# A change to a kernel

A Trainium2 kernel in raw Bass. Each change is traced through the code before it is run; then its result is given, and at the end why.

## The kernel

This version passes the check below. Parts that the changes do not touch are left out, as marked.

~~~python
import concourse.bass as bass
from concourse import mybir
from contextlib import ExitStack
def xattn_moe_ffn_kernel(nc, x, ctx, w_q, w_kv, w_c, nw, nb, wg, inter_w, inter_b, output_w, output_b,
                         res_inter_w, res_inter_b, res_output_w, res_output_b, res_coef, out):
    f32 = mybir.dt.float32
    f32r = mybir.dt.float32r
    bf16 = mybir.dt.bfloat16
    f16 = mybir.dt.float16
    u32 = mybir.dt.uint32
    ALU = mybir.AluOpType
    ACT = mybir.ActivationFunctionType
    AX = mybir.AxisListType.X
    P = 128
    NBATCH, L, D = x.shape
    S = NBATCH * L
    DH = w_kv.shape[1] // 2
    NH = D // DH
    E, _, F = inter_w.shape
    KC = D // P
    FC = F // P
    T = 2
    UT = T * P
    U = S // UT
    CAP = -(-S // E)
    assert CAP == UT and L == P and KC == 2
    N = U + E
    REP = 6
    QPART = (0, 0, 0, 1, 1, 2)
    KPART = (0, 1, 2, 0, 1, 0)
    KS = REP * DH
    VW = 3 * DH + 1
    NG = E + 2
    SCALE = float(DH) ** -0.5
    ROW = D + 2
    R_RES, R_NW, R_NB = E * FC, E * FC + FC, E * FC + FC + KC
    NVEC = R_NB + KC
    x_v = x.rearrange("(u t) p d -> u p t d", t=T)
    ctx_v = ctx.rearrange("(u t) p d -> u p t d", t=T)
    out_v = out.rearrange("(b p) d -> b p d", p=P)
    dram_q = nc.dram_tensor("dram_q", [2, 3, D, UT], bf16).ap()
    disp = nc.dram_tensor("dispatched", [E * CAP + S, ROW], f32).ap()
    plan = [("small", 0), ("ln1", 0), ("wload", 0)]
    def front(u):
        return [("xn", u), ("tr", u), ("qkv", u), ("vt", u), ("stack", u)]
    def scores(u):
        return [("A", u, 0), ("A", u, 1), ("M", u)]
    def back(u):
        return [("B", u, 0), ("B", u, 1), ("PV", u, 0), ("PV", u, 1), ("oT", u), ("proj", u), ("ln2", u)]
    def gate(u):
        return [("cT", u), ("lg", u), ("lgT", u), ("loc", u)]
    def mlp(n):
        return [("up", n, c) for c in range(FC // 2)]
    def down(n):
        return [("down", n, t) for t in range(T)]
    def split(j):
        return [("wsplit", j)] + ([("wload", j + 1)] if j + 1 < 2 * E + 2 else [])
    def merge(main, extra):
        merged, done = [], 0
        for i, step in enumerate(main):
            merged.append(step)
            upto = (i + 1) * len(extra) // len(main)
            merged += extra[done:upto]
            done = upto
        return merged
    plan += front(0) + [("ln1", 1)] + scores(0) + front(1) + split(0) + split(1)
    for u in range(U):
        attention = back(u)
        if u + 1 < U:
            attention += scores(u + 1)
        attention += gate(u)
        if u + 2 < U:
            attention += front(u + 2)
        plan += merge(attention, (mlp(u - 1) if u >= 1 else []) + (down(u - 2) if u >= 2 else []))
    plan += split(2)
    for n in range(U - 1, N):
        if n >= U:
            plan += [("ein", n - U)]
        plan += merge(mlp(n), down(n - 1))
        if n - U + 1 < E:
            j = 2 * (n - U + 1) + 2
            plan += (split(j) if j > 2 else []) + split(j + 1)
    plan += down(N - 1)
    plan += [("end", 0)]
    with ExitStack() as ex:
        def sb(name, shape, dt, stack=ex):
            return stack.enter_context(nc.sbuf_tensor(name, shape, dt))
        ident = sb("ident", [P, P], f32)
        tri = sb("tri", [P, P], bf16)
        ones = sb("ones", [P, P], bf16)
        past = sb("past", [P, NBATCH], f32)
# ... lines 92 to 114 left out
        slot = sb("slot", [P, NBATCH], u32)
        core = sb("core", [P, 2, T, ROW], f32)
        t32 = sb("t32", [P, KC, UT], f32)
        xin_hi = sb("xin_hi", [P, 2, KC, UT], f32r)
        xin_lo = sb("xin_lo", [P, 2, KC, UT], f32r)
        h32 = sb("h32", [P, 2, 2, UT], f32)
        h_hi = sb("h_hi", [P, 2, FC, UT], f32r)
        h_lo = sb("h_lo", [P, 2, FC, UT], f32r)
        dtmp = sb("dtmp", [P, 2, D], f32)
        raw = sb("raw", [P, 2048], f32)
        w1r_hi = sb("w1r_hi", [P, KC, F], f32r)
        w1r_lo = sb("w1r_lo", [P, KC, F], f32r)
        w2r_hi = sb("w2r_hi", [P, FC, D], f32r)
        w2r_lo = sb("w2r_lo", [P, FC, D], f32r)
        wg_raw = sb("wg_raw", [P, KC, NG], f32)
        wg_hi = sb("wg_hi", [P, KC, NG], f32r)
        wg_lo = sb("wg_lo", [P, KC, NG], f32r)
        lgs = sb("lgs", [NG, UT], f32)
        gmax = sb("gmax", [P, T, 2], f32)
# ... lines 134 to 138 left out
        before = sb("before", [P, T, E], bf16)
# ... lines 140 to 151 left out
        xn = sb("xn", [P, T, D], f32, att)
# ... lines 153 to 176 left out
        p_hi = sb("p_hi", [P, 2, NH, P], f16, att)
        p_lo = sb("p_lo", [P, 2, NH, P], f16, att)
        p32 = sb("p32", [P, 2, 4, P], f32, att)
        o_sum = sb("o_sum", [P, NH, DH], f32, att)
        o_rec = sb("o_rec", [P, NH], f32, att)
        o_rows = sb("o_rows", [P, T, D], f32, att)
        oT_hi = sb("oT_hi", [P, KC, UT], f32r, att)
        oT_lo = sb("oT_lo", [P, KC, UT], f32r, att)
        att.close()
        w1e_hi = sb("w1e_hi", [P, KC, F], f32r)
        w1e_lo = sb("w1e_lo", [P, KC, F], f32r)
        w2e_hi = sb("w2e_hi", [P, FC, D], f32r)
        w2e_lo = sb("w2e_lo", [P, FC, D], f32r)
        drow = sb("drow", [P, 2, T, ROW], f32)
        rowid = sb("rowid", [P, 2, T], u32)
        accg = sb("accg", [P, 2, T, D], f32)
        yrow = sb("yrow", [P, 2, D], f32)
        W1 = [(w1r_hi, w1r_lo), (w1e_hi, w1e_lo)]
        W2 = [(w2r_hi, w2r_lo), (w2e_hi, w2e_lo)]
        def wset(n):
            return 0 if n < U else (n - U + 1) % 2
        bank = [ex.enter_context(nc.psum_tensor(f"bank{i}", [P, 512], f32)) for i in range(4)]
        pv = ex.enter_context(nc.psum_tensor("pv", [P, NH, 64], f32))
        ubank = [ex.enter_context(nc.psum_tensor(f"ubank{i}", [P, 2, UT], f32)) for i in range(2)]
        mbank, sbank = bank[0:2], bank[2:4]
        sems = {}
        def sem(name):
            if name not in sems:
                sems[name] = ex.enter_context(nc.semaphore(name))
            return sems[name]
        FREED = {
# ... lines 208 to 216 left out
        USES = {"small": ["vec"], "tr": ["ctxT", "xT"], "qkv": ["q", "kv"], "vt": ["v"], "M": ["M"], "oT": ["oT"],
# ... lines 218 to 229 left out
        def _(sp):
            def small(_):
                sp.dma_start(xs[:, 0:T, :], x_v[0]).then_inc(sem("x_in0"), 16)
                sp.dma_start(ctxs[:, :, :], ctx_v[0]).then_inc(sem("ctx_in"), 16)
# ... lines 234 to 251 left out
                for b in range(E // 2):
                    sp.dma_start(disp[b * 2 * CAP:(b + 1) * 2 * CAP, :].rearrange("(t p) d -> p t d", p=P),
                                 zrow[:, :, :]).then_inc(sem("disp_zero"), 16)
                sp.dma_start(out[S:S + 2 * CAP, :].rearrange("(t p) d -> p t d", p=P), zrow[:, :, 0:D])\
                  .then_inc(sem("acc_out"), 16)
            def ctx_load(u):
                sp.wait_ge(sem("ctxT_done"), u)
                sp.dma_start(ctxs[:, :, :], ctx_v[u]).then_inc(sem("ctx_in"), 16)
            def wload(j):
                if j >= 1:
                    sp.wait_ge(sem("w_lo"), j)
                e = j // 2 - 1
                src1 = res_inter_w if j < 2 else inter_w[e]
                src2 = res_output_w if j < 2 else output_w[e]
                if j % 2 == 0:
                    sp.dma_start(raw[:, :].rearrange("p (k f) -> p k f", k=KC),
                                 src1.rearrange("(k p) f -> p k f", p=P)).then_inc(sem("raw_in"), 16)
                else:
                    sp.dma_start(raw[:, :].rearrange("p (c d) -> p c d", c=FC),
                                 src2.rearrange("(c p) d -> p c d", p=P)).then_inc(sem("raw_in"), 16)
            def stack(u):
                r = u % 2
                sp.wait_ge(sem("q_parts"), u + 1)
                if u >= 2:
                    sp.wait_ge(sem(f"stack_in{r}"), 12 * 16 * (u // 2))
                sp.dma_start(dram_q[r].rearrange("a (m p) t -> p a m t", p=P), qpart[:, :, :, :])\
                  .then_inc(sem("q_spill"), 16)
                sp.wait_ge(sem("k_parts"), u + 1)
                if u >= 2:
                    sp.wait_ge(sem("b_done"), 8 * (u - 1))
                for i, part in enumerate(KPART):
                    sp.dma_start(kstack[i * DH:(i + 1) * DH, r, :], kpart[:, part, :])\
                      .then_inc(sem(f"stack_in{r}"), 16)
                sp.wait_ge(sem("q_spill"), 16 * (u + 1))
                for i, part in enumerate(QPART):
                    sp.dma_start(qstack[i * DH:(i + 1) * DH, r, :, :],
                                 dram_q[r, part].rearrange("(h d) t -> d h t", d=DH))\
                      .then_inc(sem(f"stack_in{r}"), 16)
            def maxima(u):
                sp.wait_ge(sem("m_split"), u + 1)
                for b in range(T):
                    for part in range(2):
                        sp.dma_start(qstack[KS + part:KS + part + 1, u % 2, :, b * P:(b + 1) * P],
                                     nmax[b * NH:(b + 1) * NH, part, :]).then_inc(sem(f"m_in{u % 2}"), 16)
            def expert_in(e):
                if e == 0:
                    for r in range(2):
                        sp.wait_ge(sem(f"disp_in{r}"), 16 * T * U // 2)
                if e >= 2:
                    sp.wait_ge(sem("down_read"), T * (U + e - 1))
                sp.dma_start(outb[:, e % 2, :], output_b[e].partition_broadcast(P)).then_inc(sem(f"outb_in{e % 2}"), 16)
                sp.dma_start(drow[:, e % 2, :, :], disp[e * CAP:(e + 1) * CAP, :].rearrange("(t p) d -> p t d", p=P))\
                  .then_inc(sem(f"drow_in{e % 2}"), 16)
            def down(n, t):
                if n < U:
                    sp.wait_ge(sem("acc_ready"), T * n + t + 1)
                    sp.dma_start(out_v[T * n + t], xs[:, T * n + t, :]).then_inc(sem("acc_out"), 16)
            def end(_):
                sp.wait_ge(sem("acc_out"), 16 * (NBATCH + 1))
# ... lines 311 to 329 left out
        def _(pool):
            steps = [0]
            def own(ins):
                steps[0] += 1
                ins.then_inc(sem("pool_step"), 1)
                pool.wait_ge(sem("pool_step"), steps[0])
            def small(_):
                own(pool.memset(ident[:, :], 0.0))
                pool.affine_select(out=ident[:, :], in_=ident[:, :], compare_op=ALU.not_equal, fill=1.0, base=0,
# ... lines 339 to 354 left out
                pool.memset(zrow[:, :, D + 1], 0.0).then_inc(sem("zrow_ready"), 1)
            def ln1(part):
                a, b = (0, T) if part == 0 else (T, NBATCH)
                pool.wait_ge(sem("mhalf_ready"), 1)
                pool.wait_ge(sem("ln1_var"), part + 1)
                pool.tensor_tensor(rs1[:, a:b], va1[:, a:b], mhalf[:, a:b], ALU.pow).then_inc(sem("ln1_rs"), 1)
            def ln2(u):
                c = slice(T * u, T * u + T)
                pool.wait_ge(sem("ln2_var"), u + 1)
                own(pool.tensor_tensor(y1[:, c], va2[:, c], mhalf[:, c], ALU.pow))
                own(pool.tensor_tensor(ysq[:, c], y1[:, c], y1[:, c], ALU.mult))
                own(pool.tensor_tensor(ysq[:, c], ysq[:, c], mv2[:, c, 1], ALU.mult))
                own(pool.tensor_scalar(vr2[:, c], ysq[:, c], 1e-12, None, ALU.add))
                own(pool.tensor_tensor(y2[:, c], vr2[:, c], mhalf[:, c], ALU.pow))
                pool.tensor_scalar(oneplus[:, c], y1[:, c], 1.0, None, ALU.add).then_inc(sem("ln2_done"), 1)
                pool.tensor_tensor(mrs[:, c], y1[:, c], mv2[:, c, 0], ALU.mult).then_inc(sem("ln2_done"), 1)
                pool.tensor_tensor(cscale[:, c], y1[:, c], y2[:, c], ALU.mult).then_inc(sem("ln2_done"), 1)
            def wsplit(j):
                w = wset(0 if j < 2 else U + j // 2 - 1)
                hi, lo = (W1 if j % 2 == 0 else W2)[w]
                hi = hi[:, :, :].rearrange("p a b -> p (a b)")
                lo = lo[:, :, :].rearrange("p a b -> p (a b)")
                for q in range(4):
                    c = slice(512 * q, 512 * q + 512)
                    pool.wait_ge(sem("w_hi"), 4 * j + q + 1)
                    ins = pool.tensor_tensor(lo[:, c], raw[:, c], hi[:, c].bitcast(f32), ALU.subtract)
                ins.then_inc(sem("w_lo"), 1)
            def scatter(u):
                pool.wait_ge(sem("slot_ready"), u + 1)
                if u == 0:
                    pool.wait_ge(sem("disp_zero"), 16 * (E // 2))
                for t in range(T):
                    i = T * u + t
                    pool.indirect_dma_start(out=disp[:, :], in_=core[:, u % 2, t, :], in_offset=None,
                                            out_offset=bass.IndirectOffsetOnAxis(ap=slot[:, i:i + 1], axis=0))\
                        .then_inc(sem(f"disp_in{u % 2}"), 16)
            def expert_in(e):
                pool.wait_ge(sem("rowid_ready"), e + 1)
                if e == 0:
                    pool.wait_ge(sem("acc_out"), 16 * (NBATCH + 1))
                if e >= 2:
                    pool.wait_ge(sem("y_ready"), T * (e - 1))
                    for t in range(T):
                        pool.wait_ge(sem(f"y_out{t}"), 16 * (e - 1))
                for t in range(T):
                    pool.indirect_dma_start(out=accg[:, e % 2, t, :], in_=out[:, :], out_offset=None,
                                            in_offset=bass.IndirectOffsetOnAxis(ap=rowid[:, e % 2, t:t + 1], axis=0))\
                        .then_inc(sem(f"accg_in{e % 2}"), 16)
            def down(n, t):
                e = n - U
                if e < 0:
                    return
                pool.wait_ge(sem("y_ready"), T * e + t + 1)
                pool.indirect_dma_start(out=out[:, :], in_=yrow[:, t, :], in_offset=None,
                                        out_offset=bass.IndirectOffsetOnAxis(ap=rowid[:, e % 2, t:t + 1], axis=0))\
                    .then_inc(sem(f"y_out{t}"), 16)
            def end(_):
                for t in range(T):
                    pool.wait_ge(sem(f"y_out{t}"), 16 * E)
            for step in plan:
                kind, k = step[0], step[1:]
                if kind == "small":
                    small(*k)
                elif kind == "ln1":
                    ln1(*k)
                elif kind == "ln2":
                    ln2(*k)
                elif kind == "wsplit":
                    wsplit(*k)
                elif kind == "loc":
                    scatter(*k)
                elif kind == "ein":
                    expert_in(*k)
                elif kind == "down":
                    down(*k)
                elif kind == "end":
                    end(*k)
        @block.tensor
        def _(pe):
            def claim(*key):
                held_before = before_it[key]
                if held_before is not None:
                    name, value = FREED[held_before[0]]
                    pe.wait_ge(sem(name), value(*held_before[1:]))
                return mbank[place[key]]
            def transposes(dst, src, done):
                for kc in range(KC):
                    for t in range(T):
                        o = kc * UT + t * P
                        last = nc.tensor.transpose(dst[:, o:o + P], src[:, t, kc * P:(kc + 1) * P], ident[:, :])
                last.then_inc(sem(done), 1)
            def product3(dst, w_hi, w_lo, v_hi, v_lo):
                n = len(w_hi)
                for kc in range(n):
                    nc.tensor.matmul(dst, w_hi[kc], v_hi[kc], start=(kc == 0), stop=False)
                    nc.tensor.matmul(dst, w_hi[kc], v_lo[kc], start=False, stop=False)
                    last = nc.tensor.matmul(dst, w_lo[kc], v_hi[kc], start=False, stop=(kc == n - 1))
                return last
            def chunks(a, cols=slice(None)):
                return [a[:, kc, cols] for kc in range(KC)]
            def small(_):
                pe.wait_ge(sem("ident_ready"), 1)
                pe.wait_ge(sem("vec_in"), 64)
                b = claim("vec", 0)
                nc.tensor.transpose(b[:, 0:NVEC], vrow[0:NVEC, :], ident[0:NVEC, 0:NVEC]).then_inc(sem("vec_done"), 1)
            def tr(u):
                pe.wait_ge(sem("ctx_in"), 16 * (u + 1))
                transposes(claim("ctxT", u), ctxs, "ctxT_done")
                pe.wait_ge(sem("xn_ready"), u + 1)
                transposes(claim("xT", u), xn, "xT_done")
            def qkv(u):
                if u == 0:
                    pe.wait_ge(sem("smallw_lo"), 4)
                b = claim("q", u)
                pe.wait_ge(sem("x_split"), u + 1)
                for m in range(KC):
                    c = slice(m * P, (m + 1) * P)
# ... lines 472 to 474 left out
                b = claim("kv", u)
                pe.wait_ge(sem("ctx_split"), u + 1)
                product3(b[0:64, 0:UT], chunks(wkv_hi), chunks(wkv_lo), chunks(cT_hi), chunks(cT_lo))\
                    .then_inc(sem("kv_done"), 1)
            def vt(u):
                b = claim("v", u)
                pe.wait_ge(sem("vT_ready"), u + 1)
                for t in range(T):
                    last = nc.tensor.transpose(b[:, 32 * t:32 * t + 32], vT[32:64, t * P:(t + 1) * P],
                                               ident[32:64, 32:64])
                last.then_inc(sem("v_done"), 1)
            def score_max(u, b):
                r = u % 2
                if b == 0:
                    pe.wait_ge(sem(f"stack_in{r}"), 12 * 16 * (u // 2 + 1))
                for g in range(4):
                    i = 8 * u + 4 * b + g
                    s_free(i, u, "A")
                    for h in range(4):
                        last = nc.tensor.matmul(s_bank(i, u, "A")[:, h * P:(h + 1) * P],
                                                qstack[0:KS, r, 4 * g + h, b * P:(b + 1) * P],
                                                kstack[0:KS, r, b * P:(b + 1) * P], start=True, stop=True)
                    last.then_inc(sem("a_done"), 1)
            def s_bank(i, u, kind):
                return sbank[i % 2]
            def s_free(i, u, kind):
                prev = s_prev[(kind, i)]
                if prev is not None:
                    pe.wait_ge(sem("a_read" if prev[0] == "A" else "b_exp"), prev[1] + 1)
            def max_rows(u):
                b = claim("M", u)
                pe.wait_ge(sem("a_read"), 8 * (u + 1))
                nc.tensor.transpose(b[0:T * NH, 0:P], smax[:, :], ident[:, :]).then_inc(sem("m_done"), 1)
            def scores_T(u, b):
                r = u % 2
                if b == 0:
                    pe.wait_ge(sem(f"m_in{r}"), 4 * 16 * (u // 2 + 1))
                for g in range(4):
                    i = 8 * u + 4 * b + g
                    s_free(i, u, "B")
                    nc.tensor.matmul(s_bank(i, u, "B")[:, :], kstack[:, r, b * P:(b + 1) * P],
                                     qstack[:, r, 4 * g:4 * g + 4, b * P:(b + 1) * P], start=True, stop=True)\
                        .then_inc(sem("b_done"), 1)
            def weigh(u, b):
                i = T * u + b
                pe.wait_ge(sem("v_parts"), u + 1)
                pe.wait_ge(sem("p_lo"), 4 * (i + 1))
                if i >= 1:
                    pe.wait_ge(sem("o_ready"), i)
                for h in range(NH):
                    nc.tensor.matmul(pv[:, h, 0:VW], p_hi[:, i % 2, h, :], vparts[:, u % 2, b, :],
                                     start=True, stop=False)
                    last = nc.tensor.matmul(pv[:, h, 0:VW], p_lo[:, i % 2, h, :], vparts[:, u % 2, b, :],
                                            start=False, stop=True)
                last.then_inc(sem("pv_done"), 1)
            def oT(u):
                b = claim("oT", u)
                pe.wait_ge(sem("o_ready"), T * (u + 1))
                transposes(b, o_rows, "oT_done")
            def proj(u):
                b = claim("proj", u)
                pe.wait_ge(sem("oT_split"), u + 1)
                for t in range(T):
                    c = slice(t * P, (t + 1) * P)
                    last = product3(b[:, t * D:(t + 1) * D], chunks(oT_hi, c), chunks(oT_lo, c),
                                    chunks(wc_hi), chunks(wc_lo))
                last.then_inc(sem("proj_done"), 1)
            def cT(u):
                b = claim("cT", u)
                pe.wait_ge(sem("core_ready"), u + 1)
                transposes(b, core[:, u % 2, :, 0:D], "cT_done")
            def lg(u):
                b = claim("lg", u)
                pe.wait_ge(sem("xin_lo"), u + 1)
                product3(b[0:NG, 0:UT], chunks(wg_hi), chunks(wg_lo), chunks(xin_hi[:, u % 2, :, :]),
                         chunks(xin_lo[:, u % 2, :, :])).then_inc(sem("lg_done"), 1)
            def lgT(u):
                b = claim("lgT", u)
                pe.wait_ge(sem("lg_copied"), u + 1)
                for t in range(T):
                    last = nc.tensor.transpose(b[:, t * NG:(t + 1) * NG], lgs[0:NG, t * P:(t + 1) * P],
                                               ident[0:NG, 0:NG])
                last.then_inc(sem("lgT_done"), 1)
            def loc(u):
                b = claim("loc", u)
                if u == 0:
                    pe.wait_ge(sem("route_const"), 6)
                pe.wait_ge(sem("onehot_ready"), u + 1)
                for t in range(T):
                    o = b[:, t * E:(t + 1) * E]
                    nc.tensor.matmul(o, tri[:, :], onehot[:, t, :], start=True, stop=False)
                    last = nc.tensor.matmul(o, ones[:, :], before[:, t, :], start=False, stop=True)
                last.then_inc(sem("loc_done"), 1)
            def ein(e):
                b = claim("cT", U + e)
                pe.wait_ge(sem(f"drow_in{e % 2}"), 16 * (e // 2 + 1))
                transposes(b, drow[:, e % 2, :, 0:D], "cT_done")
            def up(n, c2):
                i = (FC // 2) * n + c2
                w_hi, w_lo = W1[wset(n)]
                if c2 == 0:
                    pe.wait_ge(sem("xin_lo"), n + 1)
                    pe.wait_ge(sem("w_lo"), 1 if n < U else 2 * (n - U) + 3)
                if i >= 2:
                    pe.wait_ge(sem("gelu_done"), 2 * (i - 1))
                v_hi, v_lo = chunks(xin_hi[:, n % 2, :, :]), chunks(xin_lo[:, n % 2, :, :])
                for j in range(2):
                    c = slice((2 * c2 + j) * P, (2 * c2 + j + 1) * P)
                    last = product3(ubank[i % 2][:, j, :], chunks(w_hi, c), chunks(w_lo, c), v_hi, v_lo)
                last.then_inc(sem("up_done"), 1)
            def down(n, t):
                b = claim("down", n, t)
                w_hi, w_lo = W2[wset(n)]
                if t == 0:
                    pe.wait_ge(sem("h_lo"), (FC // 2) * (n + 1))
                    pe.wait_ge(sem("w_lo"), 2 if n < U else 2 * (n - U) + 4)
                c = slice(t * P, (t + 1) * P)
                product3(b[:, 0:D], [h_hi[:, n % 2, f, c] for f in range(FC)],
                         [h_lo[:, n % 2, f, c] for f in range(FC)],
                         [w_hi[:, f, :] for f in range(FC)], [w_lo[:, f, :] for f in range(FC)])\
                    .then_inc(sem("down_done"), 1)
            s_prev, s_order = {}, []
            for step in plan:
                if step[0] in ("A", "B"):
                    for g in range(4):
# ... lines 600 to 609 left out
        def _(act):
            def copy(dst, src, scale=1.0):
                return nc.scalar.activation(dst, src, ACT.Copy, scale=scale)
            def small(_):
                act.wait_ge(sem("small_in"), 16 * 6)
                act.wait_ge(sem("wkv_zero"), 1)
                for hi, rw in ((wq_hi, wq_raw), (wkv_hi, wkv_raw), (wc_hi, wc_raw), (wg_hi, wg_raw)):
                    copy(hi[:, :, :], rw[:, :, :]).then_inc(sem("smallw_hi"), 1)
            def tr(u):
                act.wait_ge(sem("ctxT_done"), u + 1)
                if u >= 1:
                    act.wait_ge(sem("kv_done"), u)
                copy(cT_hi[:, :, :], mbank[place[("ctxT", u)]][:, :].rearrange("p (k t) -> p k t", k=KC))\
                    .then_inc(sem("ctx_hi"), 1)
                act.wait_ge(sem("xT_done"), u + 1)
                copy(xT_hi[:, :, :], mbank[place[("xT", u)]][:, :].rearrange("p (k t) -> p k t", k=KC))\
                    .then_inc(sem("x_hi"), 1)
            def qkv(u):
                act.wait_ge(sem("q_done"), u + 1)
                if u >= 1:
# ... lines 630 to 636 left out
                b = mbank[place[("kv", u)]]
                copy(kpart[:, 0, :], b[0:DH, 0:UT]).then_inc(sem("k_hi"), 1)
                copy(vT[32:64, :], b[32:64, 0:UT]).then_inc(sem("vT_ready"), 1)
            def max_rows(u):
                act.wait_ge(sem("m_done"), u + 1)
                if u >= 1:
                    act.wait_ge(sem(f"m_in{(u - 1) % 2}"), 4 * 16 * ((u - 1) // 2 + 1))
                copy(nmax[:, 0, :], mbank[place[("M", u)]][0:T * NH, 0:P], -1.0).then_inc(sem("m_hi"), 1)
            def scores_T(u, b):
                i = T * u + b
# ... lines 647 to 657 left out
            def oT(u):
                act.wait_ge(sem("oT_done"), u + 1)
                if u >= 1:
                    act.wait_ge(sem("proj_done"), u)
                copy(oT_hi[:, :, :], mbank[place[("oT", u)]][:, :].rearrange("p (k t) -> p k t", k=KC))\
                    .then_inc(sem("oT_hi"), 1)
            def xin(n):
                act.wait_ge(sem("ao_t"), n + 1)
                if n >= 2:
                    act.wait_ge(sem("up_done"), (FC // 2) * (n - 1))
                    if n - 2 < U:
                        act.wait_ge(sem("lg_done"), n - 1)
                copy(xin_hi[:, n % 2, :, :], t32[:, :, :]).then_inc(sem("xin_hi"), 1)
            def lg(u):
                act.wait_ge(sem("lg_done"), u + 1)
                if u >= 1:
                    act.wait_ge(sem("lgT_done"), u)
                copy(lgs[:, :], mbank[place[("lg", u)]][0:NG, 0:UT]).then_inc(sem("lg_copied"), 1)
            def lgT(u):
                act.wait_ge(sem("gate_read"), u + 1)
                nc.scalar.activation(ge[:, :, :], gd[:, :, :], ACT.Exp).then_inc(sem("gate_exp"), 1)
            def wsplit(j):
                w = wset(0 if j < 2 else U + j // 2 - 1)
                hi = (W1 if j % 2 == 0 else W2)[w][0][:, :, :].rearrange("p a b -> p (a b)")
                act.wait_ge(sem("raw_in"), 16 * (j + 1))
                e = j // 2 - 1
                if e >= 0 and e % 2 == 0 and e < 2:
                    act.wait_ge(sem("lg_done"), U)
                    act.wait_ge(sem("x1_ready"), U)
                if e >= 0:
                    user = U - 1 if e == 1 else U + e - 2
                    if e >= 1:
                        act.wait_ge(sem("up_done"), (FC // 2) * (user + 1))
                        if j % 2 == 1:
                            act.wait_ge(sem("down_done"), T * (user + 1))
                for q in range(4):
                    copy(hi[:, 512 * q:512 * q + 512], raw[:, 512 * q:512 * q + 512]).then_inc(sem("w_hi"), 1)
            def up(n, c2):
                i = (FC // 2) * n + c2
                act.wait_ge(sem("up_done"), i + 1)
                if i >= 2:
                    act.wait_ge(sem("h_lo"), i - 1)
                if i == 0:
                    act.wait_ge(sem("vec_ready"), 1)
                for j in range(2):
                    col = (R_RES if n < U else (n - U) * FC) + 2 * c2 + j
                    nc.scalar.activation(h32[:, i % 2, j, :], ubank[i % 2][:, j, :], ACT.Gelu_apprx_tanh,
                                         bias=vecT[:, col:col + 1]).then_inc(sem("gelu_done"), 1)
                if n >= 2 and c2 == 0:
                    act.wait_ge(sem("down_done"), T * (n - 1))
                act.wait_ge(sem("gelu_done"), 2 * (i + 1))
                copy(h_hi[:, n % 2, 2 * c2:2 * c2 + 2, :], h32[:, i % 2, :, :]).then_inc(sem("h_hi"), 1)
            calls = {"small": small, "tr": tr, "qkv": qkv, "M": max_rows, "B": scores_T, "oT": oT, "cT": xin,
                     "ein": lambda e: xin(U + e), "lg": lg, "lgT": lgT, "wsplit": wsplit, "up": up}
# ... lines 712 to 715 left out
        def _(dve):
            V = nc.vector
            steps = [0]
            def own(ins):
                steps[0] += 1
                ins.then_inc(sem("dve_step"), 1)
                return steps[0]
            def after(n):
                dve.wait_ge(sem("dve_step"), n)
            def two(bank_):
                return bank_[:, :].rearrange("p (k t) -> p k t", k=KC)
            def small(_):
                V.memset(wkv_raw[:, :, DH:32], 0.0)
                V.memset(wkv_raw[:, :, 32 + DH:64], 0.0).then_inc(sem("wkv_zero"), 1)
                V.memset(vparts[:, :, :, 3 * DH:VW], 1.0).then_inc(sem("ones_ready"), 1)
                V.memset(kstack[KS:KS + 2, :, :], 1.0).then_inc(sem("ones_ready"), 1)
                dve.wait_ge(sem("vec_done"), 1)
                V.tensor_copy(vecT[:, :], mbank[place[("vec", 0)]][:, 0:NVEC]).then_inc(sem("vec_ready"), 1)
                for i, (hi, lo, rw) in enumerate(((wq_hi, wq_lo, wq_raw), (wkv_hi, wkv_lo, wkv_raw),
                                                  (wc_hi, wc_lo, wc_raw), (wg_hi, wg_lo, wg_raw))):
                    dve.wait_ge(sem("smallw_hi"), i + 1)
                    V.tensor_tensor(lo[:, :, :], rw[:, :, :], hi[:, :, :].bitcast(f32), ALU.subtract)\
                        .then_inc(sem("smallw_lo"), 1)
            def ln1(part):
                a, b = (0, T) if part == 0 else (T, NBATCH)
                if part == 0:
# ... lines 742 to 750 left out
                V.tensor_scalar(va1[:, a:b], mv1[:, a:b, 1], 1e-5, None, ALU.add).then_inc(sem("ln1_var"), 1)
            def norm_x(u):
                dve.wait_ge(sem("ln1_rs"), 1 if u == 0 else 2)
                if u >= 1:
                    dve.wait_ge(sem("xT_done"), u)
                for t in range(T):
                    i = T * u + t
                    ins = V.tensor_scalar(xn[:, t, :], xs[:, i, :], mv1[:, i, 0:1], rs1[:, i:i + 1],
                                          ALU.subtract, ALU.mult)
                ins.then_inc(sem("xn_ready"), 1)
            def tr(u):
                dve.wait_ge(sem("ctx_hi"), u + 1)
                V.tensor_tensor(cT_lo[:, :, :], two(mbank[place[("ctxT", u)]]), cT_hi[:, :, :].bitcast(f32),
                                ALU.subtract).then_inc(sem("ctx_split"), 1)
                dve.wait_ge(sem("x_hi"), u + 1)
                V.tensor_tensor(xT_lo[:, :, :], two(mbank[place[("xT", u)]]), xT_hi[:, :, :].bitcast(f32),
                                ALU.subtract).then_inc(sem("x_split"), 1)
            def qkv(u):
                dve.wait_ge(sem("q_hi"), u + 1)
                V.tensor_tensor(qres[:, :, :], two(mbank[place[("q", u)]]), qpart[:, 0, :, :], ALU.subtract)\
# ... lines 771 to 783 left out
            def vt(u):
                dve.wait_ge(sem("v_done"), u + 1)
                if u >= 2:
                    dve.wait_ge(sem("pv_done"), T * (u - 1))
                s = mbank[place[("v", u)]][:, 0:32 * T].rearrange("p (t d) -> p t d", t=T)[:, :, 0:DH]
                v = vparts[:, u % 2, :, :]
                after(own(V.tensor_copy(v[:, :, 0:DH], s)))
                V.tensor_tensor(vres[:, :, :], s, v[:, :, 0:DH], ALU.subtract).then_inc(sem("v_resid"), 1)
                dve.wait_ge(sem("v_resid"), u + 1)
                after(own(V.tensor_copy(v[:, :, DH:2 * DH], vres[:, :, :])))
                V.tensor_tensor(v[:, :, 2 * DH:3 * DH], vres[:, :, :], v[:, :, DH:2 * DH], ALU.subtract)\
                    .then_inc(sem("v_parts"), 1)
            def score_max(u, b):
                if u >= 1 and b == 0:
                    dve.wait_ge(sem("m_done"), u)
                for g in range(4):
                    i = 8 * u + 4 * b + g
                    dve.wait_ge(sem("a_done"), i + 1)
                    c = b * NH + 4 * g
                    V.reduce_max(smax[:, c:c + 4], sbank[i % 2][:, :].rearrange("p (h t) -> p h t", h=4), AX)\
                        .then_inc(sem("a_read"), 1)
            def max_rows(u):
                dve.wait_ge(sem("m_hi"), u + 1)
                V.scalar_tensor_tensor(out=nmax[:, 1, :], in0=mbank[place[("M", u)]][0:T * NH, 0:P], scalar=-1.0,
                                       in1=nmax[:, 0, :], op0=ALU.mult, op1=ALU.subtract).then_inc(sem("m_split"), 1)
            def scores_T(u, b):
                i = T * u + b
                for g in range(4):
                    k = 4 * i + g
                    dve.wait_ge(sem("b_exp"), k + 1)
                    V.tensor_tensor(p_lo[:, i % 2, 4 * g:4 * g + 4, :], p32[:, k % 2, :, :],
                                    p_hi[:, i % 2, 4 * g:4 * g + 4, :], ALU.subtract).then_inc(sem("p_lo"), 1)
            def weigh(u, b):
                i = T * u + b
                dve.wait_ge(sem("pv_done"), i + 1)
                if u >= 1 and b == 0:
                    dve.wait_ge(sem("oT_done"), u)
                V.reciprocal(o_rec[:, :], pv[:, :, VW - 1])
                n = own(V.tensor_reduce(o_sum[:, :, :], pv[:, :, 0:3 * DH].rearrange("p h (a d) -> p h d a", a=3),
                                        AX, ALU.add))
                after(n)
                V.tensor_tensor(o_rows[:, b, :].rearrange("p (h d) -> p h d", d=DH), o_sum[:, :, :],
                                o_rec[:, :].unsqueeze(2).broadcast_to([P, NH, DH]), ALU.mult)\
                    .then_inc(sem("o_ready"), 1)
            def oT(u):
                dve.wait_ge(sem("oT_hi"), u + 1)
                V.tensor_tensor(oT_lo[:, :, :], two(mbank[place[("oT", u)]]), oT_hi[:, :, :].bitcast(f32),
                                ALU.subtract).then_inc(sem("oT_split"), 1)
            def proj(u):
                c = slice(T * u, T * u + T)
                dve.wait_ge(sem("proj_done"), u + 1)
                V.tensor_tensor(xs[:, c, :], xs[:, c, :], mbank[place[("proj", u)]][:, :]
                                .rearrange("p (t d) -> p t d", t=T), ALU.add).then_inc(sem("x1_ready"), 1)
            def ln2(u):
                c = slice(T * u, T * u + T)
                dve.wait_ge(sem("x1_ready"), u + 1)
                for i in range(T * u, T * u + T):
                    n = own(V.bn_stats(stats[:, i, :], xs[:, i, :]))
                after(n)
                for i in range(T * u, T * u + T):
                    n = own(V.bn_aggr(mv2[:, i, :], stats[:, i, :]))
                after(n)
                V.tensor_scalar(va2[:, c], mv2[:, c, 1], 1e-5, None, ALU.add).then_inc(sem("ln2_var"), 1)
# ... lines 847 to 860 left out
            def xin(n):
                if n < U:
                    apply_ln2(n)
                dve.wait_ge(sem("cT_done"), n + 1)
                if n == 0:
                    dve.wait_ge(sem("vec_ready"), 1)
                if n >= U:
                    e = n - U
                    dve.wait_ge(sem(f"drow_in{e % 2}"), 16 * (e // 2 + 1))
                    if e >= 2:
                        dve.wait_ge(sem("y_out0"), 16 * (e - 1))
                        dve.wait_ge(sem("y_out1"), 16 * (e - 1))
                    V.tensor_copy(rowid[:, e % 2, :], drow[:, e % 2, :, D]).then_inc(sem("rowid_ready"), 1)
                for kc in range(KC):
                    ins = V.tensor_scalar(t32[:, kc, :], mbank[place[("cT", n)]][:, kc * UT:(kc + 1) * UT],
                                          vecT[:, R_NW + kc:R_NW + kc + 1], vecT[:, R_NB + kc:R_NB + kc + 1],
                                          ALU.mult, ALU.add)
                ins.then_inc(sem("ao_t"), 1)
                dve.wait_ge(sem("xin_hi"), n + 1)
                V.tensor_tensor(xin_lo[:, n % 2, :, :], t32[:, :, :], xin_hi[:, n % 2, :, :].bitcast(f32),
                                ALU.subtract).then_inc(sem("xin_lo"), 1)
            def gate(u):
                if u == 0:
# ... lines 884 to 889 left out
                V.tensor_tensor(gd[:, :, E:NG], L3[:, :, E:NG], gmax[:, :, 1:2].broadcast_to([P, T, 2]),
                                ALU.subtract).then_inc(sem("gate_read"), 1)
                dve.wait_ge(sem("gate_read"), u + 1)
                after(own(V.scalar_tensor_tensor(out=gkey[:, :, :], in0=gd[:, :, 0:E], scalar=0.0, in1=desc[:, :, :],
# ... lines 894 to 910 left out
            def place_rows(u):
# ... lines 912 to 923 left out
                V.tensor_tensor(core[:, u % 2, :, D + 1], gw[:, :], gkeep[:, :], ALU.mult)\
                    .then_inc(sem("slot_ready"), 1)
            def down(n, t):
                dve.wait_ge(sem("down_done"), T * n + t + 1)
                b = mbank[place[("down", n, t)]][:, 0:D]
                if n < U:
                    i = T * n + t
                    if i == 0:
                        dve.wait_ge(sem("resb_in"), 16)
                        after(steps[0])
                    V.tensor_tensor(dtmp[:, t, :], b, resb[:, :], ALU.add).then_inc(sem("down_read"), 1)
                    dve.wait_ge(sem("down_read"), T * n + t + 1)
                    V.scalar_tensor_tensor(out=xs[:, i, :], in0=dtmp[:, t, :], scalar=coef0[:, i:i + 1],
                                           in1=xs[:, i, :], op0=ALU.mult, op1=ALU.add).then_inc(sem("acc_ready"), 1)
                else:
                    e = n - U
                    if t == 0:
                        dve.wait_ge(sem(f"outb_in{e % 2}"), 16 * (e // 2 + 1))
                        dve.wait_ge(sem(f"accg_in{e % 2}"), 16 * T * (e // 2 + 1))
                    V.tensor_tensor(dtmp[:, t, :], b, outb[:, e % 2, :], ALU.add).then_inc(sem("down_read"), 1)
                    dve.wait_ge(sem("down_read"), T * n + t + 1)
                    if e >= 1:
                        dve.wait_ge(sem(f"y_out{t}"), 16 * e)
                    V.scalar_tensor_tensor(out=yrow[:, t, :], in0=dtmp[:, t, :],
                                           scalar=drow[:, e % 2, t, D + 1:ROW], in1=accg[:, e % 2, t, :],
                                           op0=ALU.mult, op1=ALU.add).then_inc(sem("y_ready"), 1)
            def up(n, c2):
                i = (FC // 2) * n + c2
                dve.wait_ge(sem("h_hi"), i + 1)
                V.tensor_tensor(h_lo[:, n % 2, 2 * c2:2 * c2 + 2, :], h32[:, i % 2, :, :],
                                h_hi[:, n % 2, 2 * c2:2 * c2 + 2, :].bitcast(f32), ALU.subtract)\
                    .then_inc(sem("h_lo"), 1)
            calls = {"small": small, "up": up, "ln1": ln1, "xn": norm_x, "tr": tr, "qkv": qkv, "vt": vt, "A": score_max,
                     "M": max_rows, "B": scores_T, "PV": weigh, "oT": oT, "proj": proj, "ln2": ln2, "cT": xin,
                     "ein": lambda e: xin(U + e), "lgT": gate, "loc": place_rows, "down": down}
            for step in plan:
                if step[0] in calls:
                    calls[step[0]](*step[1:])
_INS = ['x', 'ctx_1024', 'L0_xattn_w_q', 'L0_xattn_w_kv', 'L0_xattn_w_concat', 'L0_ffn_attn_nw', 'L0_ffn_attn_nb',
        'L0_ffn_wg', 'L0_ffn_inter_w', 'L0_ffn_inter_b', 'L0_ffn_output_w', 'L0_ffn_output_b', 'L0_ffn_res_inter_w',
        'L0_ffn_res_inter_b', 'L0_ffn_res_output_w', 'L0_ffn_res_output_b', 'L0_ffn_res_coef']
def kernel(**inputs):
# ... lines 966 to 971 left out
    for name in _INS:
        a = _np.ascontiguousarray(inputs[name])
        arrays[f"in_{name}"] = a
        args.append(nc.dram_tensor(f"in_{name}", a.shape, _mybir.dt.from_np(a.dtype), kind="ExternalInput").ap())
    nb, l, d = inputs['x'].shape
    args.append(nc.dram_tensor("out_rows", (nb * l + 512, d), _mybir.dt.float32, kind="ExternalOutput").ap())
# ... lines 978 to 981 left out
~~~

## The check

Each version is built for the chip and then run in the instruction-level simulator with its race detector on. The run must end, and the outputs must be finite and agree with the reference within bounds. A version can fail by a data race, a semaphore race, a deadlock, NaN or inf, wrong values, a read of memory that it has not written, or a refusal by the build. The simulator fills memory that was never written with NaN and refuses most reads of bytes that still belong to an earlier tile. The race detector takes semaphore waits and drains, with what follows from them, as order. Queue order serves between TensorE's matmuls and transposes, except in the row-tile case below; on another engine it does not order a compute instruction's write after an earlier compute instruction's read, whatever the distance. It also counts as data races, when nothing orders them, two engines on one PSUM bank and 32-partition quadrant, reads included; two matmuls from different row tiles of one tiling mode into one bank and quadrant; and two Pool instructions in which different Q7 cores both read or both write the same 16 partitions, the cores being counted from each operand's start partition. A wait on an engine's compute instruction covers its earlier compute instructions. Most reads of SBUF or PSUM bytes last written under another tensor's name are refused, padding included.

## Change 1, to the kernel above

~~~diff
--- before.py
+++ after.py
@@ -40,7 +40,7 @@
     out_v = out.rearrange("(b p) d -> b p d", p=P)
     dram_q = nc.dram_tensor("dram_q", [2, 3, D, UT], bf16).ap()
     disp = nc.dram_tensor("dispatched", [E * CAP + S, ROW], f32).ap()
-    plan = [("small", 0), ("ln1", 0), ("wload", 0)]
+    plan = [("small", 0), ("ln1", 0), ("wload", 0), ("wload", 1)]
     def front(u):
         return [("xn", u), ("tr", u), ("qkv", u), ("vt", u), ("stack", u)]
     def scores(u):
@@ -54,7 +54,7 @@
     def down(n):
         return [("down", n, t) for t in range(T)]
     def split(j):
-        return [("wsplit", j)] + ([("wload", j + 1)] if j + 1 < 2 * E + 2 else [])
+        return [("wsplit", j)] + ([("wload", j + 2)] if j + 2 < 2 * E + 2 else [])
     def merge(main, extra):
         merged, done = [], 0
         for i, step in enumerate(main):
@@ -72,14 +72,19 @@
         if u + 2 < U:
             attention += front(u + 2)
         plan += merge(attention, (mlp(u - 1) if u >= 1 else []) + (down(u - 2) if u >= 2 else []))
-    plan += split(2)
-    for n in range(U - 1, N):
-        if n >= U:
-            plan += [("ein", n - U)]
-        plan += merge(mlp(n), down(n - 1))
-        if n - U + 1 < E:
-            j = 2 * (n - U + 1) + 2
-            plan += (split(j) if j > 2 else []) + split(j + 1)
+    plan += merge(mlp(U - 1), split(2) + split(3) + down(U - 2))
+    plan += [("ein", 0)] + split(4) + split(5)
+    for e in range(E):
+        nxt = [("ein", e + 1)] if e + 1 < E else []
+        j = 2 * (e + 2) + 2
+        new = (split(j), split(j + 1)) if e + 2 < E else ([], [])
+        up, low = mlp(U + e), down(U + e - 1)
+        if e == 0:
+            plan += low[:1] + up[:2] + low[1:] + up[2:] + nxt
+        else:
+            plan += up[:1] + new[0] + low[:1] + up[1:2] + low[1:] + new[1] + up[2:3] + nxt + up[3:]
+        if e == 0:
+            plan += new[0] + new[1]
     plan += down(N - 1)
     plan += [("end", 0)]
     with ExitStack() as ex:
@@ -121,7 +126,7 @@
         h_hi = sb("h_hi", [P, 2, FC, UT], f32r)
         h_lo = sb("h_lo", [P, 2, FC, UT], f32r)
         dtmp = sb("dtmp", [P, 2, D], f32)
-        raw = sb("raw", [P, 2048], f32)
+        raw = sb("raw", [P, 2, 2048], f32)
         w1r_hi = sb("w1r_hi", [P, KC, F], f32r)
         w1r_lo = sb("w1r_lo", [P, KC, F], f32r)
         w2r_hi = sb("w2r_hi", [P, FC, D], f32r)
@@ -183,18 +188,16 @@
         oT_hi = sb("oT_hi", [P, KC, UT], f32r, att)
         oT_lo = sb("oT_lo", [P, KC, UT], f32r, att)
         att.close()
-        w1e_hi = sb("w1e_hi", [P, KC, F], f32r)
-        w1e_lo = sb("w1e_lo", [P, KC, F], f32r)
-        w2e_hi = sb("w2e_hi", [P, FC, D], f32r)
-        w2e_lo = sb("w2e_lo", [P, FC, D], f32r)
+        W1 = [(w1r_hi, w1r_lo)] + [(sb(f"w1e{i}_hi", [P, KC, F], f32r), sb(f"w1e{i}_lo", [P, KC, F], f32r))
+                                   for i in range(2)]
+        W2 = [(w2r_hi, w2r_lo)] + [(sb(f"w2e{i}_hi", [P, FC, D], f32r), sb(f"w2e{i}_lo", [P, FC, D], f32r))
+                                   for i in range(2)]
         drow = sb("drow", [P, 2, T, ROW], f32)
         rowid = sb("rowid", [P, 2, T], u32)
         accg = sb("accg", [P, 2, T, D], f32)
         yrow = sb("yrow", [P, 2, D], f32)
-        W1 = [(w1r_hi, w1r_lo), (w1e_hi, w1e_lo)]
-        W2 = [(w2r_hi, w2r_lo), (w2e_hi, w2e_lo)]
         def wset(n):
-            return 0 if n < U else (n - U + 1) % 2
+            return 0 if n < U else (n - U + 1) % 3
         bank = [ex.enter_context(nc.psum_tensor(f"bank{i}", [P, 512], f32)) for i in range(4)]
         pv = ex.enter_context(nc.psum_tensor("pv", [P, NH, 64], f32))
         ubank = [ex.enter_context(nc.psum_tensor(f"ubank{i}", [P, 2, UT], f32)) for i in range(2)]
@@ -258,17 +261,18 @@
                 sp.wait_ge(sem("ctxT_done"), u)
                 sp.dma_start(ctxs[:, :, :], ctx_v[u]).then_inc(sem("ctx_in"), 16)
             def wload(j):
-                if j >= 1:
-                    sp.wait_ge(sem("w_lo"), j)
+                if j >= 2:
+                    sp.wait_ge(sem("w_lo"), 2 * (j - 1))
+                    sp.wait_ge(sem("w_lo2"), 2 * (j - 1))
                 e = j // 2 - 1
                 src1 = res_inter_w if j < 2 else inter_w[e]
                 src2 = res_output_w if j < 2 else output_w[e]
                 if j % 2 == 0:
-                    sp.dma_start(raw[:, :].rearrange("p (k f) -> p k f", k=KC),
-                                 src1.rearrange("(k p) f -> p k f", p=P)).then_inc(sem("raw_in"), 16)
+                    sp.dma_start(raw[:, j % 2, :].rearrange("p (k f) -> p k f", k=KC),
+                                 src1.rearrange("(k p) f -> p k f", p=P)).then_inc(sem(f"raw_in{j % 2}"), 16)
                 else:
-                    sp.dma_start(raw[:, :].rearrange("p (c d) -> p c d", c=FC),
-                                 src2.rearrange("(c p) d -> p c d", p=P)).then_inc(sem("raw_in"), 16)
+                    sp.dma_start(raw[:, j % 2, :].rearrange("p (c d) -> p c d", c=FC),
+                                 src2.rearrange("(c p) d -> p c d", p=P)).then_inc(sem(f"raw_in{j % 2}"), 16)
             def stack(u):
                 r = u % 2
                 sp.wait_ge(sem("q_parts"), u + 1)
@@ -374,11 +378,11 @@
                 hi, lo = (W1 if j % 2 == 0 else W2)[w]
                 hi = hi[:, :, :].rearrange("p a b -> p (a b)")
                 lo = lo[:, :, :].rearrange("p a b -> p (a b)")
-                for q in range(4):
+                for q in range(0, 4, 2):
                     c = slice(512 * q, 512 * q + 512)
                     pool.wait_ge(sem("w_hi"), 4 * j + q + 1)
-                    ins = pool.tensor_tensor(lo[:, c], raw[:, c], hi[:, c].bitcast(f32), ALU.subtract)
-                ins.then_inc(sem("w_lo"), 1)
+                    pool.tensor_tensor(lo[:, c], raw[:, j % 2, c], hi[:, c].bitcast(f32), ALU.subtract)\
+                        .then_inc(sem("w_lo"), 1)
             def scatter(u):
                 pool.wait_ge(sem("slot_ready"), u + 1)
                 if u == 0:
@@ -569,12 +573,15 @@
                 b = claim("cT", U + e)
                 pe.wait_ge(sem(f"drow_in{e % 2}"), 16 * (e // 2 + 1))
                 transposes(b, drow[:, e % 2, :, 0:D], "cT_done")
+            def weights_in(j):
+                pe.wait_ge(sem("w_lo"), 2 * (j + 1))
+                pe.wait_ge(sem("w_lo2"), 2 * (j + 1))
             def up(n, c2):
                 i = (FC // 2) * n + c2
                 w_hi, w_lo = W1[wset(n)]
                 if c2 == 0:
                     pe.wait_ge(sem("xin_lo"), n + 1)
-                    pe.wait_ge(sem("w_lo"), 1 if n < U else 2 * (n - U) + 3)
+                    weights_in(0 if n < U else 2 * (n - U) + 2)
                 if i >= 2:
                     pe.wait_ge(sem("gelu_done"), 2 * (i - 1))
                 v_hi, v_lo = chunks(xin_hi[:, n % 2, :, :]), chunks(xin_lo[:, n % 2, :, :])
@@ -587,7 +594,7 @@
                 w_hi, w_lo = W2[wset(n)]
                 if t == 0:
                     pe.wait_ge(sem("h_lo"), (FC // 2) * (n + 1))
-                    pe.wait_ge(sem("w_lo"), 2 if n < U else 2 * (n - U) + 4)
+                    weights_in(1 if n < U else 2 * (n - U) + 3)
                 c = slice(t * P, (t + 1) * P)
                 product3(b[:, 0:D], [h_hi[:, n % 2, f, c] for f in range(FC)],
                          [h_lo[:, n % 2, f, c] for f in range(FC)],
@@ -679,19 +686,17 @@
             def wsplit(j):
                 w = wset(0 if j < 2 else U + j // 2 - 1)
                 hi = (W1 if j % 2 == 0 else W2)[w][0][:, :, :].rearrange("p a b -> p (a b)")
-                act.wait_ge(sem("raw_in"), 16 * (j + 1))
+                act.wait_ge(sem(f"raw_in{j % 2}"), 16 * (j // 2 + 1))
                 e = j // 2 - 1
-                if e >= 0 and e % 2 == 0 and e < 2:
-                    act.wait_ge(sem("lg_done"), U)
+                if 0 <= e < 2:
                     act.wait_ge(sem("x1_ready"), U)
-                if e >= 0:
-                    user = U - 1 if e == 1 else U + e - 2
-                    if e >= 1:
-                        act.wait_ge(sem("up_done"), (FC // 2) * (user + 1))
-                        if j % 2 == 1:
-                            act.wait_ge(sem("down_done"), T * (user + 1))
+                if e >= 2:
+                    user = U - 1 if e == 2 else U + e - 3
+                    act.wait_ge(sem("up_done"), (FC // 2) * (user + 1))
+                    if j % 2 == 1:
+                        act.wait_ge(sem("down_done"), T * (user + 1))
                 for q in range(4):
-                    copy(hi[:, 512 * q:512 * q + 512], raw[:, 512 * q:512 * q + 512]).then_inc(sem("w_hi"), 1)
+                    copy(hi[:, 512 * q:512 * q + 512], raw[:, j % 2, 512 * q:512 * q + 512]).then_inc(sem("w_hi"), 1)
             def up(n, c2):
                 i = (FC // 2) * n + c2
                 act.wait_ge(sem("up_done"), i + 1)
@@ -953,7 +958,17 @@
                 V.tensor_tensor(h_lo[:, n % 2, 2 * c2:2 * c2 + 2, :], h32[:, i % 2, :, :],
                                 h_hi[:, n % 2, 2 * c2:2 * c2 + 2, :].bitcast(f32), ALU.subtract)\
                     .then_inc(sem("h_lo"), 1)
-            calls = {"small": small, "up": up, "ln1": ln1, "xn": norm_x, "tr": tr, "qkv": qkv, "vt": vt, "A": score_max,
+            def wsplit(j):
+                w = wset(0 if j < 2 else U + j // 2 - 1)
+                hi, lo = (W1 if j % 2 == 0 else W2)[w]
+                hi = hi[:, :, :].rearrange("p a b -> p (a b)")
+                lo = lo[:, :, :].rearrange("p a b -> p (a b)")
+                for q in range(1, 4, 2):
+                    c = slice(512 * q, 512 * q + 512)
+                    dve.wait_ge(sem("w_hi"), 4 * j + q + 1)
+                    V.tensor_tensor(lo[:, c], raw[:, j % 2, c], hi[:, c].bitcast(f32), ALU.subtract)\
+                        .then_inc(sem("w_lo2"), 1)
+            calls = {"small": small, "wsplit": wsplit, "up": up, "ln1": ln1, "xn": norm_x, "tr": tr, "qkv": qkv, "vt": vt, "A": score_max,
                      "M": max_rows, "B": scores_T, "PV": weigh, "oT": oT, "proj": proj, "ln2": ln2, "cT": xin,
                      "ein": lambda e: xin(U + e), "lgT": gate, "loc": place_rows, "down": down}
             for step in plan:
~~~

### Trace

1. Hunks in diff order.
- Plan head: `("wload", 1)` is added.
- `split(j)` now queues `wload(j + 2)`.
- The plan tail is rewritten around `ein`, `split`, `mlp` and `down`.
- `raw` becomes `[P, 2, 2048]`, 16 KiB per partition.
- `W1`/`W2` hold three weight sets, and `wset` is taken modulo 3.
- SP `wload`: slot `j % 2`, semaphores `raw_in0/1`, waits on `w_lo` and the new `w_lo2`.
- Pool `wsplit`: quarters 0 and 2 only, two `w_lo` increments.
- PE: `weights_in`, used in `up` and `down`.
- ACT `wsplit`: new waits; the `lg_done` wait is removed.
- DVE: new `wsplit` for quarters 1 and 3, plus its entry in `calls`.

2. Sizes. `raw[:, :]` was viewed both as (k f) and (c d) with 2048 columns. KC=2 gives D=256, F=1024, FC=8. Each weight tensor is 8 KiB per partition, so an expert set is 32 KiB. Growth is 32 KiB for the second expert set, allocated after `att.close()`, plus 8 KiB for `raw`. Part of the allocations is left out, so the total cannot be formed. The printed large ones (`h_hi/h_lo` 32 KiB, `raw` 16, three sets 96, `xin` 8, the rest a few KiB each) stay well below about 208 KiB. Nothing printed points to a refusal.

3. Does a load overwrite a `raw` slot still being read? `wload(2)` waits for `w_lo` and `w_lo2` >= 2, which is the end of split 0 on both engines. `wload(5)` waits for 8, the end of splits 0..3. Pool reads after `w_hi` 4j+1 and 4j+3, DVE after 4j+2 and 4j+4, so DVE's last increment also follows ACT's last read. Each `raw_in` semaphore has one DMA in flight: load j is issued only after load j-2 was consumed. ACT waits for 16*(j//2+1): 16 for j=0 and 1, 48 for j=4. This closes.

4. Are weight sets reused too early? Expert e uses set (e+1)%3: e=0 gives 1, e=1 gives 2, e=2 gives 0, e=3 gives 1. For e=2 the user is U-1, and for e=3 it is U+0. ACT waits `up_done` for that user, and also `down_done` on odd j. Pool and DVE write `lo` behind `w_hi`, so they inherit those waits. Their old reads of `hi` precede the PE use through `weights_in`, which waits for 2*(j+1) on both counters: 2 for j=0, 10 for j=4. No gap.

5. Does the missing `lg_done` wait expose the attention bytes under sets 1 and 2? Sets 1 and 2 are first written by ACT after `x1_ready` >= U. That increment follows the last `proj`, hence the PE reads of `oT`, `p_hi`, `vparts` and the stacks, and the DMAs PE waited for. The printed tensors read by `lg` (`wg_hi`, `xin_hi`) are allocated before `att` on the outer stack. The wait that stays covers the printed overlaid tensors.

6. New DVE operands: `lo` f32r in SBUF, `raw` and `hi.bitcast(f32)` in SBUF, each 512 columns from partition 0. The form is already used in DVE `small` for f32r outputs. The two SBUF inputs start in the same quadrant. They are legal.

7. Plan tail, first part. `merge(mlp(U-1), split(2) + split(3) + down(U-2))` has 4 main and 6 extra steps: up0, wsplit2, up1, wload4, wsplit3, up2, wload5, up3, down(U-2,0), down(U-2,1). `wload(4)` needs counts of 6, met by wsplit 2, and `wload(5)` needs 8, met by wsplit 3. ACT `up(U-1,0)` needs downs up to U-3, which were queued in the attention loop. This part progresses.

8. Plan tail, second part: `[("ein", 0)] + split(4) + split(5)`, then for e=0 `low[:1] + up[:2] + low[1:]` with `low = down(U-1)`. The order is ein0, wsplit4, wload6, wsplit5, wload7, down(U-1,0), up, up, down(U-1,1). Does `ein` on Pool need something placed later?

9. Pool `expert_in(0)` runs `pool.wait_ge(sem("acc_out"), 16 * (NBATCH + 1))`. The sources of `acc_out` are one zero-fill DMA on `out[S:...]` and one DMA per `down(n, t)` with n < U in SP, T*U = NBATCH of them. SP `end` waits for exactly the same total, so all are needed. The two stores of `down(U-1, 0)` and `down(U-1, 1)` are among them. Without them the count stops at 16*(NBATCH-1).

10. What does SP do before those stores? Its plan order after `ein` 0 is `wload(6)`. That waits `w_lo` >= 2*(6-1) = 10. `w_lo` is incremented only by Pool, two per split. After splits 0..3 it is 8, and 10 needs Pool `wsplit(4)`.

11. Where is Pool `wsplit(4)`? Pool walks `for step in plan`, and `("ein", 0)` stands before `("wsplit", 4)`. Pool is therefore held on `acc_out`. The circle is: Pool waits for SP's stores of down(U-1); SP stands at `wload(6)` waiting for Pool's `wsplit(4)`. DVE's half supplies `w_lo2` = 10 freely, but that does not raise `w_lo`.

12. Could another path open the circle? PE and DVE can run down(U-1): DVE `wsplit(4)` and `(5)` need only `w_hi`, and ACT has loads 4 and 5 in `raw`. So `acc_ready` can be reached, but only SP issues the store. Before the change `down(U-1)` was merged with `mlp(U)` and preceded split(4), and `wload(4)` needed only wsplit 3, placed before `ein` 0. That ordering is gone.

13. Does `wload(6)` exist? It needs 6 < 2*E+2, so E > 2. E is not printed. The branches for e >= 2 on every engine, and `new` for e+2 < E, are made for larger E. SP's dispatch loop lies in left-out lines. The diff changes nothing there, and the scheme on the other engines is plan order.

14. Weighing. Slot reuse, set reuse and the overlay are all ordered. The cycle Pool `acc_out` → SP `wload(6)` → Pool `wsplit(4)` does not depend on timing, and no race was found ahead of it. The forecast is that the run stops for ever after `ein` 0. The remaining doubt is E = 2, or an unseen SP dispatch that differs from plan order.

Verdict before the run: it deadlocks (chance of passing: 7 in 100).

### Result

The version deadlocked.

~~~text
DeadlockException: Deadlock detected!
simulate(): machine quiescent with 13 timeline(s) still parked — deadlock:
  Core 0: SP waits for PL, PL waits for SP.
  Core 0: SP is stuck at I-319 (EventSemaphore, just before kernel.py:271): w_lo (Sem119) is 8 and must be >= 10. PL I-598 (TensorTensor, kernel.py:384) would add 1, but comes 4 instructions after I-592, where PL is stuck; 27 more instructions would add to it.
  Core 0: PL is stuck at I-592 (RegisterMove, just before kernel.py:404): acc_out (Sem108) is 240 and must be >= 272. SP I-325 (DMACopy, kernel.py:312) would add 16, but comes 4 instructions after I-319, where SP is stuck; 1 more instruction would add to it.
  Core 0: DVE is stuck at I-6648 (EventSemaphore, just before kernel.py:878): cT_done (Sem174) is 9 and must be >= 10. PE I-3421 (Matmult, kernel.py:448) would add 1, but comes 3 instructions after I-3418, where PE is stuck; 6 more instructions would add to it.
  Core 0: ACT is stuck at I-5018 (EventSemaphore, just before kernel.py:619): ao_t (Sem177) is 9 and must be >= 10. DVE I-6651 (TensorScalarPtr, kernel.py:880) would add 1, but comes 3 instructions after I-6648, where DVE is stuck; 6 more instructions would add to it.
  Core 0: PE is 
~~~

## Trying a fix

Steps 9 to 12 found this fault: acc_out 240 of 272 lacks both stores of `down(U-1)`, and w_lo 8 of 10 lacks Pool's `wsplit(4)`. Splits 4 and 5 must precede `ein` 0. SP's `down_read` wait, likewise robbed of its `wload` cover, needs `y_ready`.

~~~diff
--- before.py
+++ after.py
@@ -74,5 +74,5 @@
         plan += merge(attention, (mlp(u - 1) if u >= 1 else []) + (down(u - 2) if u >= 2 else []))
     plan += merge(mlp(U - 1), split(2) + split(3) + down(U - 2))
-    plan += [("ein", 0)] + split(4) + split(5)
+    plan += split(4) + split(5) + [("ein", 0)]
     for e in range(E):
         nxt = [("ein", e + 1)] if e + 1 < E else []
@@ -303,5 +303,5 @@
                         sp.wait_ge(sem(f"disp_in{r}"), 16 * T * U // 2)
                 if e >= 2:
-                    sp.wait_ge(sem("down_read"), T * (U + e - 1))
+                    sp.wait_ge(sem("y_ready"), T * (e - 1))
                 sp.dma_start(outb[:, e % 2, :], output_b[e].partition_broadcast(P)).then_inc(sem(f"outb_in{e % 2}"), 16)
                 sp.dma_start(drow[:, e % 2, :, :], disp[e * CAP:(e + 1) * CAP, :].rearrange("(t p) d -> p t d", p=P))\
~~~

Pool now brings w_lo to 12 before `ein` 0, so SP passes loads 6 and 7 and issues the last stores. The `drow` reload for the last two experts has no `wload` before it, and `down_read` precedes the last multiply that reads `drow`; `y_ready` follows it and needs only earlier plan steps. Space is unchanged. Left-out bank bookkeeping and reuse of attention bytes are the remaining risk. Chance of passing: 84 in 100.

The patched version passed the check.

The pass confirms that moving splits 4 and 5 opens the circle and cures it; the patched version was not run on a chip. "Splits 4 and 5 must precede `ein` 0" is too strong: putting loads 6 and 7 after the stores of `down(U-1)` would also do. Expert 0's input now queues behind both splits. The `y_ready` hunk was never tested alone, so its need is argued, not proven.

## Why change 1 failed

Each queue meets its waits in program order, by the code and the message, so a wait may not stand before work that its own producer awaits. Before the change, SP's last load ahead of the stores was `wload(4)`, which needed only `wsplit(3)`, run by Pool before `ein` 0. The Trainium skill's page on debugging hangs lists unsatisfiable semaphore waits as a cause, so a chip would hang too (not run).

The trace in hindsight. The forecast was right. Steps 9 to 11 decided it, and step 12 rightly had `down(U-1)` computed, with only its stores missing.

One side remark is false. Step 13: "The branches for e >= 2 on every engine"; SP, Pool, ACT and DVE have such a branch, but PE's printed code tests `i >= 2` and `c2 == 0`, never `e >= 2`.

Steps 10 and 13 rested on SP's left-out dispatch loop; the message confirms plan order there. Step 14's doubt about "E = 2" is settled: 28 `w_lo` increments remained after 8, which gives 36 = 2*(2*E+2), so E is 8.

The trace did not look at the reload of `drow` under `down_read`, to which the patched version gives a later wait.

To carry over. When a plan shared by several in-order queues is reordered, or a load's wait is tied to a later step, take each wait that collects another engine's output and check that the producer's queue has no earlier wait that needs, directly or through other queues, work queued behind the waiting step.
